# A change to a kernel

A Trainium2 kernel in raw Bass. Each change is traced through the code before it is run; then its result is given, and at the end why.

## The inputs

From the reference program:

~~~python
kernel_name = 'mk_xattn_ffn_d1_seqx_r4_3669d0'
~~~

The reference program's inputs, by name, type and shape:

~~~text
x: float32 [2, 512, 1024]
ctx_4096: float32 [2, 1024, 1024]
L0_xattn_x1_scale: float32 [1]
L0_xattn_x1_zp: float32 [1]
L0_xattn_x2_scale: float32 [1]
L0_xattn_x2_zp: float32 [1]
L0_ffn_W_base: float32 [1024, 1024]
L0_ffn_b_base: float32 [1024]
L0_ffn_W_router: float32 [8, 1024]
L0_ffn_A_stack: float32 [8, 16, 1024]
L0_ffn_B_stack: float32 [8, 1024, 16]
~~~

## The kernel

This version passes the check below. Parts that the changes do not touch are left out, as marked.

~~~python
from contextlib import ExitStack
import concourse.bass as bass
from concourse import mybir
P = 128
ALU = mybir.AluOpType
ACT = mybir.ActivationFunctionType
AX = mybir.AxisListType
F32 = mybir.dt.float32
F32R = mybir.dt.float32r
F16 = mybir.dt.float16
BF16 = mybir.dt.bfloat16
U8 = mybir.dt.uint8
I32 = mybir.dt.int32
U32 = mybir.dt.uint32
OFFSET = 1024.0
OFFSET_PAIR = 0x64006400
MIDDLE = 128.0
EPS = 1e-5
Y_SCALE = 1024.0
W_TOP = 16384.0
FLOOR = 1e-30
EXPONENT = 0x7F800000
RSQRT_SEED = float(0x5F3759DF)
SCALING = 2.0
def xattn_ffn(nc, x, ctx_kv, quant, w_t, bias, ar_t, b_t, out):
    B, S, D = x.shape
    T = B * S // P
    K = D // P
    ER = b_t.shape[0]
    EX = 8
    RANK = ER // EX
    AR = ar_t.shape[1] // K
    H = 512
    NH = D // H
    N = B * K
    WARM_UP = 24
    KEEP_WARM = (2, 5, 3)
    RING = 8
    TB = T // B
# ... lines 40 to 44 left out
    with ExitStack() as stack:
        def sb(name, shape, dt):
            return stack.enter_context(nc.sbuf_tensor(name, shape, dt))
        def sem(name):
            return stack.enter_context(nc.semaphore(name))
        xs = sb("xs", [P, T, D], F32)
        stage = sb("stage", [P, RING, D], F32)
# ... lines 52 to 58 left out
        w_lo = sb("w_lo", [P, K, D], F16)
        ar_raw = sb("ar_raw", [P, K, AR], F32)
        ar_hi = sb("ar_hi", [P, K, AR], F16)
# ... lines 62 to 67 left out
        junk = sb("junk", [P, 2, D], BF16)
# ... lines 69 to 72 left out
        ident16 = sb("ident16", [P, P], F16)
        ones16 = sb("ones16", [P, 3 * P], F16)
        ones_b = sb("ones_b", [P, P], BF16)
        diag = sb("diag", [P, 3, P], BF16)
# ... lines 77 to 83 left out
        mvy = sb("mvy", [P, T, 2], F32)
        mvx = sb("mvx", [P, T, 2], F32)
        bnx = sb("bnx", [P, T, 2, 6], F32)
        rsx = sb("rsx", [P, 5, T], F32)
        minus_half = sb("minus_half", [P, T], F32)
        root = sb("root", [P, 3, T], F32)
        peak = sb("peak", [P, 2 + K // 2], F32)
        top_w = sb("top_w", [P, 1], F32)
        power = sb("power", [P, 3], F32)
        scale = sb("scale", [P, 3], F32)
        root_scale = sb("root_scale", [P, 3], F32)
        ar_undo = sb("ar_undo", [P, 1], F32)
        q_scale = sb("q_scale", [P, T], F32)
        q_bias = sb("q_bias", [P, T], F32)
        rowsum = sb("rowsum", [P, T], F32)
        row_term = sb("row_term", [P, T], F32)
        y_scale = sb("y_scale", [P, T], F32)
        y_bias = sb("y_bias", [P, T], F32)
# ... lines 102 to 108 left out
        ps = stack.enter_context(nc.psum_tensor("ps", [P, 8, H], F32))
        (s12, d1, z2c, col_scale, col_bias, row_scale, row_shift, centre_1, minus_centre, den_scale,
         w_undo, ratio) = (con[:, i:i + 1] for i in range(12))
        def s1_bank(t):
            return 2 * (t % 2) if t < TB else 6
        def a1_bank(t):
            return 4 + t % 2 if t < TB else 3
        def low_bytes(tile):
            return tile.bitcast(U8)[:, 0:2 * D:2]
        def ar_bank(t):
            return 3 if t == 1 else 2
        COLSUM_BANK = 6
        WARM_BANK = 5
        PEAK_BANK = 4
        YT_BANKS = slice(6, 8)
        OUT_BANK = [4, 0]
        LAST_PIECES = ((0, H), (H, H + H // 2), (H + H // 2, D))
        PEAKS = 2 + K // 2
        quant_in = sem("quant_in")
        x0_half = sem("x0_half")
        x_in = [sem(f"x_in{t}") for t in range(T)]
        stage_in = [sem(f"stage_in{r}") for r in range(RING)]
        ar_in, b_in, bias_in = sem("ar_in"), sem("b_in"), sem("bias_in")
# ... lines 132 to 141 left out
        colsum_done, corr_ready = sem("colsum_done"), sem("corr_ready")
        x1_ready = sem("x1_ready")
        rows_summed = sem("rows_summed")
        peaks_act, diag_ready, peaks_done = sem("peaks_act"), sem("diag_ready"), sem("peaks_done")
        scale_ready, ar_hi_ready, ar_lo_ready = sem("scale_ready"), sem("ar_hi_ready"), sem("ar_lo_ready")
        w_hi_ready, w_lo_ready = sem("w_hi_ready"), sem("w_lo_ready")
        b_hi_ready, b_lo_ready = sem("b_hi_ready"), sem("b_lo_ready")
        y_measured, pool_step = sem("y_measured"), sem("pool_step")
        y_scaled, y_ready, y_transposed = sem("y_scaled"), sem("y_ready"), sem("y_transposed")
        first_half_hi, first_half_lo = sem("first_half_hi"), sem("first_half_lo")
        yt_hi_ready, yt_lo_ready = sem("yt_hi_ready"), sem("yt_lo_ready")
# ... lines 153 to 156 left out
        def ctx_staged(n):
            return stage_in[n % RING], 16 if n < K else 48
        def w_staged(k):
            return stage_in[k], 32
        block = stack.enter_context(nc.Block())
        @block.sync
        def _(sp):
            def load_x(t):
                sp.dma_start(xs[:, t, :], x_tiles[t]).then_inc(x_in[t], 16)
            def load_ctx(n):
                if n >= K:
                    sp.wait_ge(w_lo_ready, n - K + 1)
                sp.dma_start(stage[:, n % RING, :], ctx_tiles[n]).then_inc(stage_in[n % RING], 16)
            def load_w(k):
                sp.wait_ge(ctx_ready, k + 1)
                sp.dma_start(stage[:, k, :], w_tiles[k]).then_inc(stage_in[k], 16)
# ... lines 173 to 181 left out
            load_ctx(6)
            load_x(3)
            load_ctx(7)
            sp.dma_start(ar_raw[:, :, :].rearrange("p k c -> p (k c)"), ar_t).then_inc(ar_in, 16)
            for k in range(K):
                load_w(k)
            load_x(4)
            sp.dma_start(b_raw[:, :], b_t).then_inc(b_in, 16)
            sp.dma_start(bias_sb[:, :], bias.partition_broadcast(P)).then_inc(bias_in, 16)
            load_x(5)
            load_x(6)
# ... lines 193 to 195 left out
            for t in range(T - 1):
                sp.wait_ge(out_summed, t + 1)
                sp.dma_start(out_tiles[t], xs[:, t, :]).then_inc(stored, 16)
            for i, (start, end) in enumerate(LAST_PIECES):
# ... lines 200 to 203 left out
        def _(pool):
            def fill(tile):
                return nc.gpsimd.memset(tile.rearrange("p t d -> p (t d)").bitcast(U32), OFFSET_PAIR)
            steps = [0]
            def then(ins):
                steps[0] += 1
                ins.then_inc(pool_step, 1)
                pool.wait_ge(pool_step, steps[0])
            def inverse_roots(mv, w):
                whole, guess, part = root[:, 0, w], root[:, 1, w], root[:, 2, w]
                then(nc.gpsimd.tensor_scalar(whole, mv[:, w, 1], EPS, None, ALU.add))
                then(nc.gpsimd.tensor_tensor(guess, whole, minus_half[:, w], ALU.pow))
                then(nc.gpsimd.tensor_tensor(part, whole, guess, ALU.mult))
                then(nc.gpsimd.tensor_tensor(part, part, guess, ALU.mult))
                then(nc.gpsimd.tensor_scalar(part, part, -0.5, 1.5, ALU.mult, ALU.add))
                then(nc.gpsimd.tensor_tensor(guess, guess, part, ALU.mult))
                return guess
            def scale_x(first, last):
                w = slice(first, last)
                pool.wait_ge(x_measured, last)
                inverse = inverse_roots(mvx, w)
                then(nc.gpsimd.tensor_scalar(q_scale[:, w], inverse, inv_s[:, 0:1], None, ALU.mult))
                then(nc.gpsimd.tensor_tensor(root[:, 2, w], mvx[:, w, 0], q_scale[:, w], ALU.mult))
                nc.gpsimd.tensor_scalar(q_bias[:, w], root[:, 2, w], -1.0, prm[:, 1:2], ALU.mult,
                                        ALU.add).then_inc(x_scaled, last - first)
            def scale_y(t):
                w = slice(t, t + 1)
                pool.wait_ge(y_measured, t + 1)
                inverse = inverse_roots(mvy, w)
                then(nc.gpsimd.tensor_scalar(y_scale[:, w], inverse, Y_SCALE, None, ALU.mult))
                then(nc.gpsimd.tensor_tensor(root[:, 2, w], mvy[:, w, 0], y_scale[:, w], ALU.mult))
                nc.gpsimd.tensor_scalar(y_bias[:, w], root[:, 2, w], -1.0, None, ALU.mult).then_inc(y_scaled, 1)
            def make_y(t):
                pool.wait_ge(y_scaled, t + 1)
                if t > 0:
                    pool.wait_ge(y_transposed, t)
                nc.gpsimd.tensor_scalar(y[:, :], xs[:, t, :], y_scale[:, t:t + 1], y_bias[:, t:t + 1], ALU.mult,
                                        ALU.add).then_inc(y_ready, 1)
            nc.gpsimd.memset(ident[:, :], 0.0).then_inc(ident_ready, 1)
            pool.wait_ge(ident_ready, 1)
            nc.gpsimd.affine_select(out=ident[:, :], in_=ident[:, :], compare_op=ALU.not_equal, fill=1.0,
# ... lines 245 to 266 left out
        def _(act):
            def quantise_ctx(n):
                if n < 4:
                    act.wait_ge(a2_first_filled, n // 2 + 1)
                elif n in (4, 8):
                    act.wait_ge(a2_filled, n // 4)
                act.wait_ge(*ctx_staged(n))
                nc.scalar.activation(low_bytes(a2[:, n, :]), stage[:, n % RING, :], ACT.Identity,
                                     bias=prm[:, 3:4], scale=inv_s[:, 2:3]).then_inc(ctx_ready, 1)
            def make_corr(b):
                act.wait_ge(colsum_done, b + 1)
                nc.scalar.activation(corr[:, b, :].rearrange("p (h n) -> p h n", h=NH),
                                     ps[:, COLSUM_BANK:COLSUM_BANK + NH, :], ACT.Identity,
                                     bias=col_bias, scale=col_scale).then_inc(corr_ready, 1)
            def sum_row(t):
                act.wait_ge(x_quantised, t + 1)
                act.wait_ge(peaks_act, PEAKS)
                if t >= 2:
                    act.wait_ge(rows_summed, t - 1)
                nc.scalar.activation(junk[:, t % 2, :], a1[:, t, :], ACT.Copy, bias=-OFFSET - MIDDLE,
                                     accum_out=rowsum[:, t:t + 1]).then_inc(rows_summed, 1)
            def peaks_ar():
                act.wait_ge(ar_in, 16)
                nc.scalar.activation(junk[:, 0, :].rearrange("p (k c) -> p k c", k=K), ar_raw[:, :, 0:ER], ACT.Abs,
                                     accum_out=peak[:, 0:1]).then_inc(peaks_act, 1)
                nc.scalar.activation(junk[:, 1, 0:K * EX].rearrange("p (k c) -> p k c", k=K), ar_raw[:, :, ER:AR],
                                     ACT.Abs, accum_out=peak[:, 1:2]).then_inc(peaks_act, 1)
            def peak_of_two_w(i):
                act.wait_ge(*w_staged(2 * i))
                act.wait_ge(*w_staged(2 * i + 1))
                act.wait_ge(peaks_act, i + 2)
                nc.scalar.activation(junk[:, :, :], stage[:, 2 * i:2 * i + 2, :], ACT.Abs,
                                     accum_out=peak[:, 2 + i:3 + i]).then_inc(peaks_act, 1)
            def split_ar():
                act.wait_ge(scale_ready, 1)
                for cols, i in ((slice(0, ER), 0), (slice(ER, AR), 1)):
                    nc.scalar.activation(ar_hi[:, :, cols], ar_raw[:, :, cols], ACT.Identity,
                                         scale=scale[:, i:i + 1]).then_inc(ar_hi_ready, 1)
            def split_w(k):
                act.wait_ge(scale_ready, 1)
                nc.scalar.activation(w_hi[:, k, :], stage[:, k, :], ACT.Identity,
                                     scale=scale[:, 2:3]).then_inc(w_hi_ready, 1)
            def split_b():
                act.wait_ge(b_in, 16)
                nc.scalar.activation(b_hi[:, :], b_raw[:, :], ACT.Copy).then_inc(b_hi_ready, 1)
            def make_y(t):
                act.wait_ge(y_scaled, t + 1)
                act.wait_ge(y_transposed, t)
                nc.scalar.activation(y[:, :], xs[:, t, :], ACT.Identity, bias=y_bias[:, t:t + 1],
                                     scale=y_scale[:, t:t + 1]).then_inc(y_ready, 1)
            def split_first_yt():
                act.wait_ge(y_transposed, 1)
                for h, ready in ((0, first_half_hi), (1, yt_hi_ready)):
                    nc.scalar.activation(yt_hi[:, 0, h * K // 2:(h + 1) * K // 2, :].rearrange("p k c -> p (k c)"),
                                         ps[:, YT_BANKS.start + h, :], ACT.Copy).then_inc(ready, 1)
            def split_yt(t):
                act.wait_ge(y_transposed, t + 1)
                nc.scalar.activation(yt_hi[:, t % 2, :, :].rearrange("p (h k) c -> p h (k c)", h=2),
                                     ps[:, YT_BANKS, :], ACT.Copy).then_inc(yt_hi_ready, 1)
            def gate_weight(t):
                act.wait_ge(gate_diff, t + 1)
                nc.scalar.activation(gate[:, 1:2], gate[:, 0:1], ACT.Exp, scale=ar_undo[:, 0:1]).then_inc(gate_exp, 1)
            def split_hct(t):
                act.wait_ge(hc_transposed, t + 1)
                nc.scalar.activation(hct_hi[:, :], ps[:, ar_bank(t), 0:P], ACT.Copy).then_inc(hct_hi_ready, 1)
            act.dma_start(prm[:, :], quant.partition_broadcast(P)).then_inc(quant_in, 16)
            act.wait_ge(ones_ready, 1)
            nc.scalar.activation(gate[:, 0:1], ones16[:, 0:1], ACT.Copy)
            act.wait_ge(quant_in, 16)
            act.wait_ge(consts_ready, 1)
            for n in range(K):
                quantise_ctx(n)
            peaks_ar()
            act.wait_ge(consts_ready, 2)
            make_corr(0)
            for i in range(K // 2):
                peak_of_two_w(i)
            split_first_yt()
            for k in range(K):
                split_w(k)
            split_yt(1)
            split_ar()
            split_b()
            for n in range(K, K + 6):
                quantise_ctx(n)
            gate_weight(0)
            for n in range(K + 6, N):
# ... lines 354 to 371 left out
        def _(dve):
            steps = [0]
            def then(ins):
                steps[0] += 1
                ins.then_inc(vec_step, 1)
                dve.wait_ge(vec_step, steps[0])
            def add_corr(t):
                dve.wait_ge(x1_summed, t + 1)
                dve.wait_ge(corr_ready, t // TB + 1)
                nc.vector.tensor_tensor(xs[:, t, :], xs[:, t, :], corr[:, t // TB, :], ALU.add).then_inc(x1_ready, 1)
                dve.wait_ge(x1_ready, t + 1)
            def statistics_y(t):
                nc.vector.bn_stats(bny[:, t, 0, :], xs[:, t, 0:H])
                then(nc.vector.bn_stats(bny[:, t, 1, :], xs[:, t, H:D]))
                nc.vector.bn_aggr(mvy[:, t, :], bny[:, t, :, :].rearrange("p a b -> p (a b)")).then_inc(y_measured, 1)
            def statistics_x(t):
                dve.wait_ge(x0_half if t == 0 else x_in[t], 16)
                nc.vector.bn_stats(bnx[:, t, 0, :], xs[:, t, 0:H])
                dve.wait_ge(x_in[t], 16)
                then(nc.vector.bn_stats(bnx[:, t, 1, :], xs[:, t, H:D]))
                nc.vector.bn_aggr(mvx[:, t, :], bnx[:, t, :, :].rearrange("p a b -> p (a b)")).then_inc(x_measured, 1)
# ... lines 393 to 411 left out
            def quantise_x(t):
                if t == 4:
                    dve.wait_ge(a1_rest_filled, 1)
                dve.wait_ge(x_scaled, t + 1)
                nc.vector.tensor_scalar(low_bytes(a1[:, t, :]), xs[:, t, :], q_scale[:, t:t + 1],
                                        q_bias[:, t:t + 1], ALU.mult, ALU.add).then_inc(x_quantised, 1)
            def take_a1t(t):
                dve.wait_ge(a1_transposed, t + 1)
                if t >= 4:
                    dve.wait_ge(stage1_done, t - 3)
                nc.vector.tensor_scalar(a1_t[:, t % 4, :, :].rearrange("p k c -> p (k c)"),
                                        ps[:, a1_bank(t), :].bitcast(F16), minus_centre, None,
                                        ALU.add).then_inc(a1t_ready, 1)
            def sum_x1(t):
                dve.wait_ge(stage1_done, t + 1)
                dve.wait_ge(x_quantised, t + 1)
                nc.vector.scalar_tensor_tensor(
                    out=xs[:, t, :].rearrange("p (h n) -> p h n", h=NH),
                    in0=ps[:, s1_bank(t):s1_bank(t) + 2, :], scalar=s12,
                    in1=xs[:, t, :].rearrange("p (h n) -> p h n", h=NH),
                    op0=ALU.mult, op1=ALU.add).then_inc(x1_summed, 1)
            def spread_peaks():
                dve.wait_ge(peaks_act, PEAKS)
                then(nc.vector.tensor_reduce(top_w[:, :], peak[:, 2:PEAKS], AX.X, ALU.max))
                for i, peaks in enumerate((peak[:, 0:1], peak[:, 1:2], top_w[:, :])):
                    nc.vector.tensor_scalar(diag[:, i, :], ident16[:, :], peaks, None, ALU.mult).then_inc(diag_ready, 1)
            def make_scales():
                dve.wait_ge(peaks_done, 1)
                then(nc.vector.tensor_reduce(power[:, :], ps[:, PEAK_BANK, 0:3 * P].rearrange("p (g n) -> p g n", g=3),
                                             AX.X, ALU.max))
                then(nc.vector.tensor_scalar(power[:, :], power[:, :], FLOOR, None, ALU.max))
                then(nc.vector.tensor_scalar(power[:, :].bitcast(I32), power[:, :].bitcast(I32), EXPONENT, None,
                                             ALU.bitwise_and))
                then(nc.vector.reciprocal(root_scale[:, :], power[:, :]))
                nc.vector.tensor_scalar(scale[:, :], root_scale[:, :], W_TOP, None, ALU.mult).then_inc(scale_ready, 1)
                nc.vector.tensor_scalar(ar_undo[:, :], power[:, 1:2], 1.0 / (W_TOP * Y_SCALE), None, ALU.mult)
                then(nc.vector.tensor_scalar(ratio, root_scale[:, 0:1], 1.0 / SCALING, None, ALU.mult))
                nc.vector.tensor_scalar(w_undo, power[:, 2:3], 1.0 / (W_TOP * Y_SCALE), None, ALU.mult)
                then(nc.vector.tensor_scalar(den_scale, power[:, 2:3], ratio, None, ALU.mult))
            def split_ar():
                dve.wait_ge(ar_hi_ready, 2)
                for cols, i in ((slice(0, ER), 0), (slice(ER, AR), 1)):
                    nc.vector.scalar_tensor_tensor(out=ar_lo[:, :, cols], in0=ar_raw[:, :, cols],
                                                   scalar=scale[:, i:i + 1], in1=ar_hi[:, :, cols],
                                                   op0=ALU.mult, op1=ALU.subtract).then_inc(ar_lo_ready, 1)
            def split_w(k):
                dve.wait_ge(w_hi_ready, k + 1)
                nc.vector.scalar_tensor_tensor(out=w_lo[:, k, :], in0=stage[:, k, :], scalar=scale[:, 2:3],
                                               in1=w_hi[:, k, :], op0=ALU.mult,
                                               op1=ALU.subtract).then_inc(w_lo_ready, 1)
            def split_b():
                dve.wait_ge(b_hi_ready, 1)
                nc.vector.tensor_tensor(b_lo[:, :], b_raw[:, :], b_hi[:, :].bitcast(F32),
                                        ALU.subtract).then_inc(b_lo_ready, 1)
            def split_first_yt():
                for h, hi_ready, lo_ready in ((0, first_half_hi, first_half_lo), (1, yt_hi_ready, yt_lo_ready)):
                    part = (slice(None), 0, slice(h * K // 2, (h + 1) * K // 2))
                    dve.wait_ge(hi_ready, 1)
                    nc.vector.tensor_tensor(yt_lo[part].rearrange("p k c -> p (k c)"), ps[:, YT_BANKS.start + h, :],
                                            yt_hi[part].rearrange("p k c -> p (k c)"),
                                            ALU.subtract).then_inc(lo_ready, 1)
            def split_yt(t):
                def halves(a):
                    return a.rearrange("p (h k) c -> p h (k c)", h=2)
                dve.wait_ge(yt_hi_ready, t + 1)
                nc.vector.tensor_tensor(halves(yt_lo[:, t % 2, :, :]), ps[:, YT_BANKS, :],
                                        halves(yt_hi[:, t % 2, :, :]), ALU.subtract).then_inc(yt_lo_ready, 1)
            def gate_tile(t):
                logits = ps[:, ar_bank(t), ER:AR]
                dve.wait_ge(ar_done, t + 1)
                then(nc.vector.max(top[:, :], logits))
                nc.vector.tensor_scalar(gate[:, 0:1], top[:, 1:2], top[:, 0:1], None,
                                        ALU.subtract).then_inc(gate_diff, 1)
                then(nc.vector.max_index(top_i[:, :], top[:, :], logits))
                then(nc.vector.tensor_copy(top_f[:, :], top_i[:, :]))
                dve.wait_ge(gate_exp, t + 1)
                then(nc.vector.tensor_scalar(gate[:, 2:3], gate[:, 1:2], 1.0, den_scale, ALU.add, ALU.mult))
                then(nc.vector.reciprocal(gate[:, 3:4], gate[:, 2:3]))
                nc.vector.tensor_scalar(c1[:, :], expert[:, :], top_f[:, 0:1], gate[:, 3:4], ALU.is_equal, ALU.mult)
                then(nc.vector.tensor_scalar(gate[:, 4:5], gate[:, 1:2], gate[:, 3:4], None, ALU.mult))
                then(nc.vector.tensor_scalar(c2[:, :], expert[:, :], top_f[:, 1:2], gate[:, 4:5],
                                             ALU.is_equal, ALU.mult))
                then(nc.vector.tensor_tensor(cw[:, :], c1[:, :], c2[:, :], ALU.add))
                if t > 0:
                    dve.wait_ge(hc_transposed, t)
                nc.vector.tensor_tensor(hc[:, :].rearrange("p (e r) -> p e r", e=EX),
                                        ps[:, ar_bank(t), 0:ER].rearrange("p (e r) -> p e r", e=EX),
                                        cw[:, :].unsqueeze(2).to_broadcast([P, EX, RANK]),
                                        ALU.mult).then_inc(hc_ready, 1)
            def split_hct(t):
                dve.wait_ge(hct_hi_ready, t + 1)
                nc.vector.tensor_tensor(hct_lo[:, :], ps[:, ar_bank(t), 0:P], hct_hi[:, :].bitcast(F32),
                                        ALU.subtract).then_inc(hct_lo_ready, 1)
            def add_bias(t):
                dve.wait_ge(rows_summed, t + 1)
                then(nc.vector.tensor_scalar(row_term[:, t:t + 1], rowsum[:, t:t + 1], row_shift, row_scale,
                                             ALU.add, ALU.mult))
                dve.wait_ge(y_ready, t + 1)
                dve.wait_ge(bias_in, 16)
                nc.vector.scalar_tensor_tensor(out=xs[:, t, :], in0=xs[:, t, :], scalar=row_term[:, t:t + 1],
                                               in1=bias_sb[:, :], op0=ALU.add, op1=ALU.add).then_inc(bias_added, 1)
            def sum_out(t):
                dve.wait_ge(out_done, t + 1)
                dve.wait_ge(bias_added, t + 1)
                nc.vector.scalar_tensor_tensor(
                    out=xs[:, t, :].rearrange("p (h n) -> p h n", n=H),
                    in0=ps[:, OUT_BANK[t % 2]:OUT_BANK[t % 2] + NH, :], scalar=w_undo,
                    in1=xs[:, t, :].rearrange("p (h n) -> p h n", n=H),
                    op0=ALU.mult, op1=ALU.add).then_inc(out_summed, 1)
            nc.vector.memset(ones16[:, :], 1.0).then_inc(ones_ready, 1)
            nc.vector.memset(ones_b[:, :], 1.0).then_inc(ones_ready, 1)
            nc.vector.memset(a2[:, 0:2, :].rearrange("p t d -> p (t d)").bitcast(U32),
                             OFFSET_PAIR).then_inc(a2_first_filled, 1)
            dve.wait_ge(ident_ready, 2)
            nc.vector.tensor_copy(ident16[:, :], ident[:, :]).then_inc(ident16_ready, 1)
            for tile, first, filled in ((a1, 0, a1_filled), (a2, 2, a2_first_filled), (a1, 2, a1_filled)):
                nc.vector.memset(tile[:, first:first + 2, :].rearrange("p t d -> p (t d)").bitcast(U32),
                                 OFFSET_PAIR).then_inc(filled, 1)
            dve.wait_ge(quant_in, 16)
            nc.vector.reciprocal(inv_s[:, 0:1], prm[:, 0:1])
            nc.vector.reciprocal(inv_s[:, 2:3], prm[:, 2:3]).then_inc(consts_ready, 1)
            nc.vector.tensor_scalar(s12, prm[:, 0:1], prm[:, 2:3], None, ALU.mult)
            nc.vector.tensor_scalar(z2c, prm[:, 3:4], OFFSET, None, ALU.add)
# ... lines 535 to 554 left out
            nc.vector.tensor_copy(expert[:, :], expert_i[:, :])
            sum_x1(0)
            quantise_x(2)
            take_a1t(2)
            add_corr(0)
            statistics_y(0)
            quantise_x(3)
            sum_x1(1)
            take_a1t(3)
            sum_x1(2)
            spread_peaks()
            make_scales()
            split_first_yt()
            add_corr(1)
            statistics_y(1)
            sum_x1(3)
            for k in range(4):
                split_w(k)
            split_yt(1)
            split_ar()
            for k in range(4, K):
                split_w(k)
            add_corr(2)
            statistics_y(2)
            gate_tile(0)
# ... lines 580 to 619 left out
        def _(pe):
            def keep_warm(n):
                for _ in range(n):
                    nc.tensor.matmul(ps[:, WARM_BANK, 0:3 * P], ones16[:, 0:P], ones16[:, :], start=True, stop=True)
            def transpose_a1(t):
                pe.wait_ge(x_quantised, t + 1)
                if t == TB:
                    pe.wait_ge(x1_summed, TB)
                elif t >= 2:
                    pe.wait_ge(a1t_ready, t - 1 if t < TB else t)
                bank = ps[:, a1_bank(t), :].bitcast(F16)
                for k in range(K):
                    last = nc.tensor.transpose(bank[:, k * P:(k + 1) * P], a1[:, t, k * P:(k + 1) * P], ident16[:, :])
                last.then_inc(a1_transposed, 1)
            def column_sums(b, k):
                pe.wait_ge(ctx_ready, b * K + k + 1)
                for h in range(NH):
                    last = nc.tensor.matmul(ps[:, COLSUM_BANK + h, :], ones16[:, 0:P],
                                            a2[:, b * K + k, h * H:(h + 1) * H], start=k == 0, stop=k == K - 1)
                if k == K - 1:
                    last.then_inc(colsum_done, 1)
            def product(t, k):
                n = t // TB * K + k
                pe.wait_ge(ctx_ready, n + 1)
                for h in range(NH):
                    last = nc.tensor.matmul(ps[:, s1_bank(t) + h, :], a1_t[:, t % 4, k, :],
                                            a2[:, n, h * H:(h + 1) * H], start=k == 0, stop=k == K - 1)
                if k == K - 1:
                    last.then_inc(stage1_done, 1)
            def late_product(t):
                pe.wait_ge(a1t_ready, t + 1)
                pe.wait_ge(corr_ready, 2)
                for k in range(K):
                    product(t, k)
            def transpose_y(t):
                pe.wait_ge(y_ready, t + 1)
                bank = YT_BANKS.start
                for k in range(K):
                    last = nc.tensor.transpose(ps[:, bank + k // 4, (k % 4) * P:(k % 4 + 1) * P],
                                               y[:, k * P:(k + 1) * P], ident[:, :])
                last.then_inc(y_transposed, 1)
            def transpose_hc(t):
                pe.wait_ge(hc_ready, t + 1)
                nc.tensor.transpose(ps[:, ar_bank(t), 0:P], hc[:, :], ident[:, :]).then_inc(hc_transposed, 1)
            def narrow(t):
                dst = ps[:, ar_bank(t), 0:AR]
                p = t % 2
                for k in range(K):
                    nc.tensor.matmul(dst, yt_hi[:, p, k, :], ar_hi[:, k, :], start=k == 0, stop=False)
                    nc.tensor.matmul(dst, yt_hi[:, p, k, :], ar_lo[:, k, :], start=False, stop=False)
                    last = nc.tensor.matmul(dst, yt_lo[:, p, k, :], ar_hi[:, k, :], start=False, stop=k == K - 1)
                last.then_inc(ar_done, 1)
            def lora(t, halves=range(NH), stop=False):
                pe.wait_ge(hct_lo_ready, t + 1)
                for part, rhs in ((hct_hi, b_hi), (hct_hi, b_lo), (hct_lo, b_hi)):
                    for h in halves:
                        ins = nc.tensor.matmul(ps[:, OUT_BANK[t % 2] + h, :], part[:, :], rhs[:, h * H:(h + 1) * H],
                                               start=False, stop=stop and part is hct_lo)
                if stop:
                    ins.then_inc(out_done, 1)
            def wide(t, k, stop, halves=range(NH), parts=(0, 1, 2)):
                p = t % 2
                hi, lo = yt_hi[:, p, k, :], yt_lo[:, p, k, :]
                every = ((hi, w_hi), (hi, w_lo), (lo, w_hi))
                for i in parts:
                    part, rhs = every[i]
                    for h in halves:
                        ins = nc.tensor.matmul(ps[:, OUT_BANK[p] + h, :], part, rhs[:, k, h * H:(h + 1) * H],
                                               start=k == 0 and i == 0, stop=stop and i == 2)
                if stop:
                    ins.then_inc(out_done, 1)
# ... lines 691 to 696 left out
            keep_warm(KEEP_WARM[1])
            pe.wait_ge(ident16_ready, 1)
            transpose_a1(0)
            column_sums(0, 2)
            keep_warm(KEEP_WARM[2])
            for t in range(TB):
                pe.wait_ge(a1t_ready, t + 1)
                if t >= 2:
                    pe.wait_ge(x1_summed, t - 1)
                for k in range(K):
                    if t == TB - 1 and k == 3:
                        pe.wait_ge(diag_ready, 3)
                        nc.tensor.matmul(ps[:, PEAK_BANK, 0:3 * P], ones_b[:, :],
                                         diag[:, :, :].rearrange("p g n -> p (g n)"),
                                         start=True, stop=True).then_inc(peaks_done, 1)
                    product(t, k)
                    if t == 0 and k >= 3:
                        column_sums(0, k)
                    if t + 1 < TB and k == 4:
                        transpose_a1(t + 1)
                    if t == TB - 1 and k == 4:
                        transpose_y(0)
            for k in range(K):
                pe.wait_ge(w_hi_ready, k + 1)
                if k == 0:
                    pe.wait_ge(first_half_lo, 1)
                if k == K // 2:
                    pe.wait_ge(yt_lo_ready, 1)
                wide(0, k, False, parts=(0, 2))
            transpose_y(1)
            pe.wait_ge(x1_summed, TB)
            pe.wait_ge(yt_lo_ready, 2)
            for k in range(K):
                wide(1, k, False, parts=(0, 2))
            pe.wait_ge(ar_lo_ready, 2)
            narrow(0)
            for k in range(K):
                pe.wait_ge(w_lo_ready, k + 1)
                wide(0, k, False, parts=(1,))
            narrow(1)
            transpose_hc(0)
            for k in range(K):
                wide(1, k, False, parts=(1,))
                if k == 4:
                    pe.wait_ge(b_lo_ready, 1)
                    lora(0, stop=True)
                if k == 6:
                    transpose_y(2)
            transpose_hc(1)
            pe.wait_ge(yt_lo_ready, 3)
            for k in range(K):
                column_sums(1, k)
            lora(1, stop=True)
            for t in range(2, T - 1):
                pe.wait_ge(yt_lo_ready, t + 1)
                narrow(t)
                pe.wait_ge(out_summed, t - 1)
# ... lines 754 to 777 left out
def kernel(x, ctx_4096, L0_xattn_x1_scale, L0_xattn_x1_zp, L0_xattn_x2_scale, L0_xattn_x2_zp,
# ... lines 779 to 782 left out
    D = x.shape[-1]
# ... lines 784 to 796 left out
    args = {name: nc.dram_tensor(f"in_{name}", a.shape, mybir.dt.from_np(a.dtype), kind="ExternalInput").ap()
            for name, a in arrays.items()}
    args["out"] = nc.dram_tensor("out_dram", x.shape, F32, kind="ExternalOutput").ap()
# ... lines 800 to 803 left out
~~~

## The check

Each version is built for the chip and then run in the instruction-level simulator with its race detector on. The run must end, and the outputs must be finite and agree with the reference within bounds. A version can fail by a data race, a semaphore race, a deadlock, NaN or inf, wrong values, a read of memory that it has not written, or a refusal by the build. The simulator fills memory that was never written with NaN and refuses most reads of bytes that still belong to an earlier tile.

## Change 1, to the kernel above

~~~diff
--- before.py
+++ after.py
@@ -22,6 +22,7 @@
 EXPONENT = 0x7F800000
 RSQRT_SEED = float(0x5F3759DF)
 SCALING = 2.0
+POWER_SUM = float(268 << 23)
 def xattn_ffn(nc, x, ctx_kv, quant, w_t, bias, ar_t, b_t, out):
     B, S, D = x.shape
     T = B * S // P
@@ -87,11 +88,13 @@
         rsx = sb("rsx", [P, 5, T], F32)
         minus_half = sb("minus_half", [P, T], F32)
         root = sb("root", [P, 3, T], F32)
-        peak = sb("peak", [P, 2 + K // 2], F32)
+        peak_ar = sb("peak_ar", [P, 2], F32)
+        peak_w = sb("peak_w", [P, K], F32)
         top_w = sb("top_w", [P, 1], F32)
-        power = sb("power", [P, 3], F32)
-        scale = sb("scale", [P, 3], F32)
-        root_scale = sb("root_scale", [P, 3], F32)
+        power_ar = sb("power_ar", [P, 2], F32)
+        power_w = sb("power_w", [P, 1], F32)
+        scale_ar = sb("scale_ar", [P, 2], F32)
+        scale_w = sb("scale_w", [P, 1], F32)
         ar_undo = sb("ar_undo", [P, 1], F32)
         q_scale = sb("q_scale", [P, T], F32)
         q_bias = sb("q_bias", [P, T], F32)
@@ -119,11 +122,12 @@
             return 3 if t == 1 else 2
         COLSUM_BANK = 6
         WARM_BANK = 5
-        PEAK_BANK = 4
+        PEAK_W_BANK = 4
+        PEAK_AR_BANK = 2
         YT_BANKS = slice(6, 8)
         OUT_BANK = [4, 0]
         LAST_PIECES = ((0, H), (H, H + H // 2), (H + H // 2, D))
-        PEAKS = 2 + K // 2
+        PEAKS_W = K - 1
         quant_in = sem("quant_in")
         x0_half = sem("x0_half")
         x_in = [sem(f"x_in{t}") for t in range(T)]
@@ -142,8 +146,12 @@
         colsum_done, corr_ready = sem("colsum_done"), sem("corr_ready")
         x1_ready = sem("x1_ready")
         rows_summed = sem("rows_summed")
-        peaks_act, diag_ready, peaks_done = sem("peaks_act"), sem("diag_ready"), sem("peaks_done")
-        scale_ready, ar_hi_ready, ar_lo_ready = sem("scale_ready"), sem("ar_hi_ready"), sem("ar_lo_ready")
+        floor_set = sem("floor_set")
+        w_peaks, w_diag_ready, w_peaks_spread, w_scale_ready = (sem(n) for n in ("w_peaks", "w_diag_ready",
+                                                                              "w_peaks_spread", "w_scale_ready"))
+        ar_peaks, ar_diag_ready, ar_peaks_spread, ar_scale_ready = (
+            sem(n) for n in ("ar_peaks", "ar_diag_ready", "ar_peaks_spread", "ar_scale_ready"))
+        ar_hi_ready, ar_lo_ready = sem("ar_hi_ready"), sem("ar_lo_ready")
         w_hi_ready, w_lo_ready = sem("w_hi_ready"), sem("w_lo_ready")
         b_hi_ready, b_lo_ready = sem("b_hi_ready"), sem("b_lo_ready")
         y_measured, pool_step = sem("y_measured"), sem("pool_step")
@@ -182,9 +190,9 @@
             load_ctx(6)
             load_x(3)
             load_ctx(7)
-            sp.dma_start(ar_raw[:, :, :].rearrange("p k c -> p (k c)"), ar_t).then_inc(ar_in, 16)
             for k in range(K):
                 load_w(k)
+            sp.dma_start(ar_raw[:, :, :].rearrange("p k c -> p (k c)"), ar_t).then_inc(ar_in, 16)
             load_x(4)
             sp.dma_start(b_raw[:, :], b_t).then_inc(b_in, 16)
             sp.dma_start(bias_sb[:, :], bias.partition_broadcast(P)).then_inc(bias_in, 16)
@@ -209,6 +217,14 @@
                 steps[0] += 1
                 ins.then_inc(pool_step, 1)
                 pool.wait_ge(pool_step, steps[0])
+            def inverse_root(mv, t):
+                w = slice(t, t + 1)
+                whole, guess, part = root[:, 0, w], root[:, 1, w], root[:, 2, w]
+                then(nc.gpsimd.tensor_scalar(whole, mv[:, w, 1], EPS, None, ALU.add))
+                then(nc.gpsimd.tensor_tensor(guess, whole, minus_half[:, w], ALU.pow))
+                then(nc.gpsimd.tensor_scalar(part, whole, guess, guess, ALU.mult, ALU.mult))
+                then(nc.gpsimd.tensor_scalar(part, part, -0.5, 1.5, ALU.mult, ALU.add))
+                return guess, part
             def inverse_roots(mv, w):
                 whole, guess, part = root[:, 0, w], root[:, 1, w], root[:, 2, w]
                 then(nc.gpsimd.tensor_scalar(whole, mv[:, w, 1], EPS, None, ALU.add))
@@ -229,10 +245,10 @@
             def scale_y(t):
                 w = slice(t, t + 1)
                 pool.wait_ge(y_measured, t + 1)
-                inverse = inverse_roots(mvy, w)
-                then(nc.gpsimd.tensor_scalar(y_scale[:, w], inverse, Y_SCALE, None, ALU.mult))
-                then(nc.gpsimd.tensor_tensor(root[:, 2, w], mvy[:, w, 0], y_scale[:, w], ALU.mult))
-                nc.gpsimd.tensor_scalar(y_bias[:, w], root[:, 2, w], -1.0, None, ALU.mult).then_inc(y_scaled, 1)
+                guess, part = inverse_root(mvy, t)
+                then(nc.gpsimd.tensor_scalar(y_scale[:, w], guess, part, Y_SCALE, ALU.mult, ALU.mult))
+                nc.gpsimd.tensor_scalar(y_bias[:, w], mvy[:, w, 0], y_scale[:, w], -1.0, ALU.mult,
+                                        ALU.mult).then_inc(y_scaled, 1)
             def make_y(t):
                 pool.wait_ge(y_scaled, t + 1)
                 if t > 0:
@@ -280,32 +296,38 @@
                                      bias=col_bias, scale=col_scale).then_inc(corr_ready, 1)
             def sum_row(t):
                 act.wait_ge(x_quantised, t + 1)
-                act.wait_ge(peaks_act, PEAKS)
+                act.wait_ge(w_peaks, PEAKS_W)
+                act.wait_ge(ar_peaks, 2)
                 if t >= 2:
                     act.wait_ge(rows_summed, t - 1)
                 nc.scalar.activation(junk[:, t % 2, :], a1[:, t, :], ACT.Copy, bias=-OFFSET - MIDDLE,
                                      accum_out=rowsum[:, t:t + 1]).then_inc(rows_summed, 1)
             def peaks_ar():
                 act.wait_ge(ar_in, 16)
+                act.wait_ge(w_peaks, PEAKS_W)
                 nc.scalar.activation(junk[:, 0, :].rearrange("p (k c) -> p k c", k=K), ar_raw[:, :, 0:ER], ACT.Abs,
-                                     accum_out=peak[:, 0:1]).then_inc(peaks_act, 1)
+                                     accum_out=peak_ar[:, 0:1]).then_inc(ar_peaks, 1)
                 nc.scalar.activation(junk[:, 1, 0:K * EX].rearrange("p (k c) -> p k c", k=K), ar_raw[:, :, ER:AR],
-                                     ACT.Abs, accum_out=peak[:, 1:2]).then_inc(peaks_act, 1)
-            def peak_of_two_w(i):
-                act.wait_ge(*w_staged(2 * i))
-                act.wait_ge(*w_staged(2 * i + 1))
-                act.wait_ge(peaks_act, i + 2)
-                nc.scalar.activation(junk[:, :, :], stage[:, 2 * i:2 * i + 2, :], ACT.Abs,
-                                     accum_out=peak[:, 2 + i:3 + i]).then_inc(peaks_act, 1)
+                                     ACT.Abs, accum_out=peak_ar[:, 1:2]).then_inc(ar_peaks, 1)
+            def peak_of_first_w():
+                act.wait_ge(*w_staged(0))
+                act.wait_ge(*w_staged(1))
+                nc.scalar.activation(junk[:, :, :], stage[:, 0:2, :], ACT.Abs,
+                                     accum_out=peak_w[:, 0:1]).then_inc(w_peaks, 1)
+            def peak_of_w(k):
+                act.wait_ge(*w_staged(k))
+                act.wait_ge(w_peaks, max(k - 2, 1))
+                nc.scalar.activation(junk[:, k % 2, :], stage[:, k, :], ACT.Abs,
+                                     accum_out=peak_w[:, k - 1:k]).then_inc(w_peaks, 1)
             def split_ar():
-                act.wait_ge(scale_ready, 1)
+                act.wait_ge(ar_scale_ready, 1)
                 for cols, i in ((slice(0, ER), 0), (slice(ER, AR), 1)):
                     nc.scalar.activation(ar_hi[:, :, cols], ar_raw[:, :, cols], ACT.Identity,
-                                         scale=scale[:, i:i + 1]).then_inc(ar_hi_ready, 1)
+                                         scale=scale_ar[:, i:i + 1]).then_inc(ar_hi_ready, 1)
             def split_w(k):
-                act.wait_ge(scale_ready, 1)
+                act.wait_ge(w_scale_ready, 1)
                 nc.scalar.activation(w_hi[:, k, :], stage[:, k, :], ACT.Identity,
-                                     scale=scale[:, 2:3]).then_inc(w_hi_ready, 1)
+                                     scale=scale_w[:, 0:1]).then_inc(w_hi_ready, 1)
             def split_b():
                 act.wait_ge(b_in, 16)
                 nc.scalar.activation(b_hi[:, :], b_raw[:, :], ACT.Copy).then_inc(b_hi_ready, 1)
@@ -336,18 +358,20 @@
             act.wait_ge(consts_ready, 1)
             for n in range(K):
                 quantise_ctx(n)
-            peaks_ar()
             act.wait_ge(consts_ready, 2)
             make_corr(0)
-            for i in range(K // 2):
-                peak_of_two_w(i)
+            peak_of_first_w()
+            for k in range(2, K):
+                peak_of_w(k)
             split_first_yt()
             for k in range(K):
                 split_w(k)
             split_yt(1)
+            peaks_ar()
+            quantise_ctx(K)
             split_ar()
             split_b()
-            for n in range(K, K + 6):
+            for n in range(K + 1, K + 6):
                 quantise_ctx(n)
             gate_weight(0)
             for n in range(K + 6, N):
@@ -380,10 +404,14 @@
                 dve.wait_ge(corr_ready, t // TB + 1)
                 nc.vector.tensor_tensor(xs[:, t, :], xs[:, t, :], corr[:, t // TB, :], ALU.add).then_inc(x1_ready, 1)
                 dve.wait_ge(x1_ready, t + 1)
-            def statistics_y(t):
+            def first_half_y(t):
                 nc.vector.bn_stats(bny[:, t, 0, :], xs[:, t, 0:H])
+            def second_half_y(t):
                 then(nc.vector.bn_stats(bny[:, t, 1, :], xs[:, t, H:D]))
                 nc.vector.bn_aggr(mvy[:, t, :], bny[:, t, :, :].rearrange("p a b -> p (a b)")).then_inc(y_measured, 1)
+            def statistics_y(t):
+                first_half_y(t)
+                second_half_y(t)
             def statistics_x(t):
                 dve.wait_ge(x0_half if t == 0 else x_in[t], 16)
                 nc.vector.bn_stats(bnx[:, t, 0, :], xs[:, t, 0:H])
@@ -430,33 +458,48 @@
                     in0=ps[:, s1_bank(t):s1_bank(t) + 2, :], scalar=s12,
                     in1=xs[:, t, :].rearrange("p (h n) -> p h n", h=NH),
                     op0=ALU.mult, op1=ALU.add).then_inc(x1_summed, 1)
-            def spread_peaks():
-                dve.wait_ge(peaks_act, PEAKS)
-                then(nc.vector.tensor_reduce(top_w[:, :], peak[:, 2:PEAKS], AX.X, ALU.max))
-                for i, peaks in enumerate((peak[:, 0:1], peak[:, 1:2], top_w[:, :])):
-                    nc.vector.tensor_scalar(diag[:, i, :], ident16[:, :], peaks, None, ALU.mult).then_inc(diag_ready, 1)
-            def make_scales():
-                dve.wait_ge(peaks_done, 1)
-                then(nc.vector.tensor_reduce(power[:, :], ps[:, PEAK_BANK, 0:3 * P].rearrange("p (g n) -> p g n", g=3),
+            def spread_w_peaks():
+                dve.wait_ge(w_peaks, PEAKS_W)
+                then(nc.vector.tensor_reduce(top_w[:, :], peak_w[:, :], AX.X, ALU.max))
+                nc.vector.tensor_scalar(diag[:, 0, :], ident16[:, :], top_w[:, :], None,
+                                        ALU.mult).then_inc(w_diag_ready, 1)
+            def make_w_scale():
+                dve.wait_ge(w_peaks_spread, 1)
+                then(nc.vector.tensor_reduce(power_w[:, :], ps[:, PEAK_W_BANK, 0:P], AX.X, ALU.max))
+                then(nc.vector.tensor_scalar(power_w[:, :].bitcast(I32), power_w[:, :].bitcast(I32), EXPONENT, None,
+                                             ALU.bitwise_and))
+                nc.vector.tensor_scalar(scale_w[:, :].bitcast(I32), power_w[:, :].bitcast(I32), -1.0, POWER_SUM,
+                                        ALU.mult, ALU.add).then_inc(w_scale_ready, 1)
+            def spread_ar_peaks():
+                dve.wait_ge(ar_peaks, 2)
+                for i in range(2):
+                    nc.vector.tensor_scalar(diag[:, 1 + i, :], ident16[:, :], peak_ar[:, i:i + 1], None,
+                                            ALU.mult).then_inc(ar_diag_ready, 1)
+            def make_ar_scale():
+                dve.wait_ge(ar_peaks_spread, 1)
+                then(nc.vector.tensor_reduce(power_ar[:, :],
+                                             ps[:, PEAK_AR_BANK, 0:2 * P].rearrange("p (g n) -> p g n", g=2),
                                              AX.X, ALU.max))
-                then(nc.vector.tensor_scalar(power[:, :], power[:, :], FLOOR, None, ALU.max))
-                then(nc.vector.tensor_scalar(power[:, :].bitcast(I32), power[:, :].bitcast(I32), EXPONENT, None,
+                then(nc.vector.tensor_scalar(power_ar[:, :], power_ar[:, :], FLOOR, None, ALU.max))
+                then(nc.vector.tensor_scalar(power_ar[:, :].bitcast(I32), power_ar[:, :].bitcast(I32), EXPONENT, None,
                                              ALU.bitwise_and))
-                then(nc.vector.reciprocal(root_scale[:, :], power[:, :]))
-                nc.vector.tensor_scalar(scale[:, :], root_scale[:, :], W_TOP, None, ALU.mult).then_inc(scale_ready, 1)
-                nc.vector.tensor_scalar(ar_undo[:, :], power[:, 1:2], 1.0 / (W_TOP * Y_SCALE), None, ALU.mult)
-                then(nc.vector.tensor_scalar(ratio, root_scale[:, 0:1], 1.0 / SCALING, None, ALU.mult))
-                nc.vector.tensor_scalar(w_undo, power[:, 2:3], 1.0 / (W_TOP * Y_SCALE), None, ALU.mult)
-                then(nc.vector.tensor_scalar(den_scale, power[:, 2:3], ratio, None, ALU.mult))
+                nc.vector.tensor_scalar(scale_ar[:, :].bitcast(I32), power_ar[:, :].bitcast(I32), -1.0, POWER_SUM,
+                                        ALU.mult, ALU.add).then_inc(ar_scale_ready, 1)
+            def make_undo():
+                dve.wait_ge(ar_scale_ready, 1)
+                nc.vector.tensor_scalar(ar_undo[:, :], power_ar[:, 1:2], 1.0 / (W_TOP * Y_SCALE), None, ALU.mult)
+                nc.vector.tensor_scalar(w_undo, power_w[:, :], 1.0 / (W_TOP * Y_SCALE), None, ALU.mult)
+                then(nc.vector.tensor_scalar(ratio, scale_ar[:, 0:1], 1.0 / (W_TOP * SCALING), None, ALU.mult))
+                then(nc.vector.tensor_scalar(den_scale, power_w[:, :], ratio, None, ALU.mult))
             def split_ar():
                 dve.wait_ge(ar_hi_ready, 2)
                 for cols, i in ((slice(0, ER), 0), (slice(ER, AR), 1)):
                     nc.vector.scalar_tensor_tensor(out=ar_lo[:, :, cols], in0=ar_raw[:, :, cols],
-                                                   scalar=scale[:, i:i + 1], in1=ar_hi[:, :, cols],
+                                                   scalar=scale_ar[:, i:i + 1], in1=ar_hi[:, :, cols],
                                                    op0=ALU.mult, op1=ALU.subtract).then_inc(ar_lo_ready, 1)
             def split_w(k):
                 dve.wait_ge(w_hi_ready, k + 1)
-                nc.vector.scalar_tensor_tensor(out=w_lo[:, k, :], in0=stage[:, k, :], scalar=scale[:, 2:3],
+                nc.vector.scalar_tensor_tensor(out=w_lo[:, k, :], in0=stage[:, k, :], scalar=scale_w[:, 0:1],
                                                in1=w_hi[:, k, :], op0=ALU.mult,
                                                op1=ALU.subtract).then_inc(w_lo_ready, 1)
             def split_b():
@@ -522,6 +565,7 @@
             nc.vector.memset(ones_b[:, :], 1.0).then_inc(ones_ready, 1)
             nc.vector.memset(a2[:, 0:2, :].rearrange("p t d -> p (t d)").bitcast(U32),
                              OFFSET_PAIR).then_inc(a2_first_filled, 1)
+            nc.vector.memset(peak_w[:, PEAKS_W:K], FLOOR).then_inc(floor_set, 1)
             dve.wait_ge(ident_ready, 2)
             nc.vector.tensor_copy(ident16[:, :], ident[:, :]).then_inc(ident16_ready, 1)
             for tile, first, filled in ((a1, 0, a1_filled), (a2, 2, a2_first_filled), (a1, 2, a1_filled)):
@@ -555,25 +599,32 @@
             nc.vector.tensor_copy(expert[:, :], expert_i[:, :])
             sum_x1(0)
             quantise_x(2)
+            quantise_x(3)
             take_a1t(2)
             add_corr(0)
             statistics_y(0)
-            quantise_x(3)
+            take_a1t(3)
             sum_x1(1)
-            take_a1t(3)
+            add_corr(1)
+            first_half_y(1)
+            dve.wait_ge(floor_set, 1)
+            spread_w_peaks()
+            second_half_y(1)
+            make_w_scale()
+            split_first_yt()
             sum_x1(2)
-            spread_peaks()
-            make_scales()
-            split_first_yt()
-            add_corr(1)
-            statistics_y(1)
             sum_x1(3)
             for k in range(4):
                 split_w(k)
             split_yt(1)
+            for k in range(4, 6):
+                split_w(k)
+            spread_ar_peaks()
+            split_w(6)
+            make_ar_scale()
+            split_w(7)
             split_ar()
-            for k in range(4, K):
-                split_w(k)
+            make_undo()
             add_corr(2)
             statistics_y(2)
             gate_tile(0)
@@ -704,11 +755,6 @@
                 if t >= 2:
                     pe.wait_ge(x1_summed, t - 1)
                 for k in range(K):
-                    if t == TB - 1 and k == 3:
-                        pe.wait_ge(diag_ready, 3)
-                        nc.tensor.matmul(ps[:, PEAK_BANK, 0:3 * P], ones_b[:, :],
-                                         diag[:, :, :].rearrange("p g n -> p (g n)"),
-                                         start=True, stop=True).then_inc(peaks_done, 1)
                     product(t, k)
                     if t == 0 and k >= 3:
                         column_sums(0, k)
@@ -716,32 +762,44 @@
                         transpose_a1(t + 1)
                     if t == TB - 1 and k == 4:
                         transpose_y(0)
+            pe.wait_ge(w_diag_ready, 1)
+            nc.tensor.matmul(ps[:, PEAK_W_BANK, 0:P], ones_b[:, :], diag[:, 0, :],
+                             start=True, stop=True).then_inc(w_peaks_spread, 1)
             for k in range(K):
                 pe.wait_ge(w_hi_ready, k + 1)
+                wide(0, k, False, parts=(0,))
                 if k == 0:
                     pe.wait_ge(first_half_lo, 1)
                 if k == K // 2:
                     pe.wait_ge(yt_lo_ready, 1)
-                wide(0, k, False, parts=(0, 2))
-            transpose_y(1)
+                wide(0, k, False, parts=(2,))
+                if k == 2:
+                    transpose_y(1)
             pe.wait_ge(x1_summed, TB)
+            pe.wait_ge(yt_hi_ready, 2)
+            for k in range(K):
+                wide(1, k, False, parts=(0,))
+            pe.wait_ge(ar_diag_ready, 2)
+            nc.tensor.matmul(ps[:, PEAK_AR_BANK, 0:2 * P], ones_b[:, :],
+                             diag[:, 1:3, :].rearrange("p g n -> p (g n)"),
+                             start=True, stop=True).then_inc(ar_peaks_spread, 1)
             pe.wait_ge(yt_lo_ready, 2)
             for k in range(K):
-                wide(1, k, False, parts=(0, 2))
-            pe.wait_ge(ar_lo_ready, 2)
-            narrow(0)
+                wide(1, k, False, parts=(2,))
             for k in range(K):
                 pe.wait_ge(w_lo_ready, k + 1)
                 wide(0, k, False, parts=(1,))
+            pe.wait_ge(ar_lo_ready, 2)
+            narrow(0)
             narrow(1)
-            transpose_hc(0)
             for k in range(K):
                 wide(1, k, False, parts=(1,))
-                if k == 4:
+                if k == 3:
+                    transpose_hc(0)
+                if k == 6:
                     pe.wait_ge(b_lo_ready, 1)
                     lora(0, stop=True)
-                if k == 6:
-                    transpose_y(2)
+            transpose_y(2)
             transpose_hc(1)
             pe.wait_ge(yt_lo_ready, 3)
             for k in range(K):
~~~

### Trace

1. The hunks, in order.
- Constant `POWER_SUM = 268 << 23` is added.
- `peak`, `power`, `scale` and `root_scale` are split into AR and W buffers. `peak_w` is [P, K].
- `PEAK_BANK` 4 becomes `PEAK_W_BANK` 4 and `PEAK_AR_BANK` 2. `PEAKS_W` = 7.
- Semaphores `floor_set`, `w_*` and `ar_*` replace `peaks_act`, `diag_ready`, `peaks_done` and `scale_ready`.
- SP: the `ar_raw` load moves behind the W loads.
- Pool: `inverse_root` shortens `scale_y`.
- ACT: W peaks come first, per tile; `peaks_ar` goes behind `split_yt(1)`, and `quantise_ctx(K)` precedes `split_ar`.
- DVE: statistics are split in halves, the scale chain is split in two, and the order changes.
- PE: the peak matmuls move; `wide(0)` is split by part; `transpose_y(1)` goes inside the loop at k == 2; the narrow, lora and hc work is reordered.

2. Scale arithmetic. After the mask, `power_w` holds e<<23. The new line gives (268 − e)<<23, that is the float 2^(141−e), which equals 16384 / 2^(e−127). Does fp32 keep this exact and inside int32? All terms are small multiples of 2^23, hence exact; the floor 1e-30 has e = 27, giving 241<<23, below 2^31. The Trainium skill's VectorE page says integers are converted to fp32 and are exact only below 2^24 in general, but multiples of 2^23 with a 9-bit factor need no rounding. Values are right.

3. `peak_w` coverage. `peak_of_first_w` writes column 0, and `peak_of_w(k)` for k = 2..7 writes columns 1..6. The memset `peak_w[:, PEAKS_W:K]` writes column 7. The reduce reads 0..7 behind `wait_ge(w_peaks, 7)` and `wait_ge(floor_set, 1)`. The count is 1 + 6 = 7. Every byte has a writer.

4. `junk` reuse. k = 2 and k = 3 wait for `w_peaks` 1 (the double write). k = 4 waits for 2, which is k = 2's increment; k = 7 waits for 5, which is k = 5's. `peaks_ar` waits for 7, and `sum_row` waits for both semaphores. Closed.

5. Pool. `part = whole*guess*guess`, then 1.5 − 0.5·part, then `y_scale = guess*part*1024` and `y_bias = mean*y_scale*-1`. This is the old algebra, each step behind `then`; pointer scalars are [P, 1] F32. No fault.

6. DVE and PE order over the first tiles, with K = 8 and TB taken as 4. `transpose_a1(3)` in t = 2 needs `x_quantised` 4, and `quantise_x(3)` is now earlier. t = 3 needs `a1t_ready` 4 and `x1_summed` 2; DVE gives these in `take_a1t(3)` and `sum_x1(1)`, which need `a1_transposed` 4, given in t = 2, and of `stage1_done` only 2. `transpose_y(0)` at t = 3, k = 4 needs `statistics_y(0)`, which precedes. The W peak matmul needs `w_diag_ready`, reached after `first_half_y(1)`, with `w_peaks` supplied by ACT, which by then waits only on loads and `corr`. No cycle.

7. Bank 4. The W peak matmul writes it after `a1t_ready` 4, so `take_a1t(2)` has read it. `wide(0, 0)` overwrites it after `w_hi_ready` 1, which follows `w_scale_ready`, which follows the DVE reduce. Ordered.

8. `transpose_y(1)` at k == 2. It writes `ps[:, bank + k // 4, ...]`, banks 6 and 7. Who reads those before? ACT `split_first_yt` copies bank 6 (`first_half_hi`) and bank 7 (`yt_hi_ready`). DVE `split_first_yt` reads bank 6 and increments `first_half_lo`, then reads bank 7 and increments `yt_lo_ready`. Which of these have ended when PE issues the transposes?
- PE waits passed by then: `w_hi_ready` 1, 2, 3; `first_half_lo` 1 at k == 0; and inside `transpose_y(1)`, `y_ready` 2.
- `wait_ge(yt_lo_ready, 1)` stands at k == K // 2 = 4, two trips later.
- `w_hi_ready` 3 comes from ACT `split_w(2)`, behind ACT's two copies on its FIFO queue, so the ACT reads are covered.
- `first_half_lo` 1 covers only the DVE read of bank 6. The DVE read of bank 7 is the next instruction on that queue.

9. Could `y_ready` 2 bring the missing order? Pool's `make_y(1)` waits for `y_scaled` 2 and `y_transposed` 1; `scale_y(1)` waits for `y_measured` 2, incremented by `second_half_y(1)`. In the DVE list `second_half_y(1)` stands before `make_w_scale()` and `split_first_yt()`. So the chain carries only DVE work before the bank 7 read. ACT's printed list has no `make_y` between `split_first_yt` and `split_w(2)`, and its own wait would be the same `y_scaled`. Pool's call list is left out; its printed helpers contain no wait on `yt_lo_ready`.

10. Could `w_hi_ready` carry it? ACT's `split_w` waits for `w_scale_ready`, incremented in `make_w_scale`, again before DVE's `split_first_yt`. ACT waits for nothing from the DVE bank 7 read. So the DVE read of `ps[:, 7, :]` for `yt_lo` and the PE write of bank 7 for y tile 1 have no edge. In the old code the transpose stood after the loop and thus after `yt_lo_ready` 1. The PSUM page says two engines on one bank and quadrant are not arbitrated by hardware, so this is a genuine conflict, not only an order of values. Three ACT splits usually leave time for the read, but timing is no order.

11. Remaining places, AR path. Bank 2 is written by the AR peak matmul after `x1_summed` 4, so `sum_x1(3)` has read it; `narrow(0)` waits for `ar_lo_ready` 2, behind the reduce. `wide(1)` into banks 0 and 1 also follows `x1_summed` 4. `split_yt(1)` on ACT needs `y_transposed` 2, given inside the loop at k == 2; PE there needs only `w_hi_ready` 3. `quantise_ctx(8)` needs `stage_in[0]` 48, loaded after `w_lo_ready` 1, which DVE gives before any AR wait. No deadlock.

12. Tail. `transpose_y(2)` follows the wait for `yt_lo_ready` 2, and `column_sums(1, k)` follows `yt_lo_ready` 3. `transpose_hc(0)` waits for `hc_ready` 1; `gate_weight(0)` comes after contexts up to 13, which need `w_lo_ready` 6, given before the gate. `make_undo` orders `ratio` before `den_scale` with `then`. Nothing further.

13. Weighing. Operands, counts and values hold, and no cycle appears. One fault stands: at k == 2 PE rewrites bank 7 with only the first half's `first_half_lo` waited for, while DVE's read of the second half is unordered. The detector is expected to report the PSUM access pair between the DVE `yt_lo` subtraction and the PE transpose. The forecast is a data race.

Verdict before the run: it fails with a data race (chance of passing: 8 in 100).

### Result

The version failed with a data race.

~~~text
PsumBankConflict: PSUM bank conflict (core 0): PE WRITE(ps) and the earlier DVE READ(ps) both use PSUM bank 7, partitions 0-31, and nothing orders them: the earlier instruction is DVE instruction #74 and engine PE is only synchronized with DVE instructions through #73.
Prior Instruction I-686 : DVE TensorTensor wait:S[yt_hi_ready]>=1 out=[dt.float16@yt_lo_set+512:[[2048, 128], [1, 512]]] in=[dt.float32@ps_set+3584:[[4096, 128], [1, 512]], dt.float16@yt_hi_set+512:[[2048, 128], [1, 512]]] op=AluOpType.subtract  update:S[yt_lo_ready]++1
Current Instruction I-1352 :  PE Matmult out=[dt.float32@ps_set+3584:[[4096, 128], [1, 128]]] in=[dt.float32@ident_set:[[128, 128], [1, 128]], dt.float32@y_set+512:[[1024, 128], [1, 128]]] start_tensor_calc=True stop_tensor_calc=True is_transpose=True tile_size=(128, 128) tile_position=(0, 0) 
~~~

## Trying a fix

Step 8 found this: the TensorTensor reading `ps_set+3584` (bank 7) is DVE instruction #74, which increments `yt_lo_ready`; PE, having waited only for `first_half_lo`, is synchronized through #73. I-1352 belongs to `transpose_y(1)`. The `yt_lo_ready` wait must come before it, at `k == 2`.

~~~diff
--- before.py
+++ after.py
@@ -771,5 +771,5 @@
                 if k == 0:
                     pe.wait_ge(first_half_lo, 1)
-                if k == K // 2:
+                if k == 2:
                     pe.wait_ge(yt_lo_ready, 1)
                 wide(0, k, False, parts=(2,))
~~~

The wait now covers the bank 7 read before `transpose_y(1)` and still covers the second-half use of `yt_lo` from k = 4. DVE's `split_first_yt` needs only the W peak matmul, issued before this loop, and ACT's copies, so no cycle arises. The second `yt_lo_ready` increment needs `y_transposed` 2, hence follows the wait. The remaining risk is a fault in the reordered AR or gate work, or one resting on left-out lines. Chance of passing: 87 in 100.

The patched version passed the check.

The pass confirms the cure. The patched version was not run on a chip. At `k == 2` the two `parts=(2,)` matmuls, which need only the first half, also wait; directly before `transpose_y(1)` spares them. "must", "at `k == 2`": an earlier trip would do too. "waited only for `first_half_lo`": PE also waited for `w_hi_ready` and `y_ready`.

## Why change 1 failed

The PSUM page of the Trainium skill gives the rule: accesses by two engines to one bank and quadrant need an order, and hardware does not arbitrate. Before the change `transpose_y(1)` stood after the loop, behind the `yt_lo_ready` wait. If the two overlapped, a chip would raise `PSUM_COLLISION`, and later transposed data could reach `yt_lo`.

The trace in hindsight. The forecast of the trace was right. Step 8 decided it; steps 9 and 10 ruled out `y_ready` and `w_hi_ready` as substitutes. Step 9 rested partly on Pool's left-out call list and step 6 on TB = 4; the message settles that no hidden edge existed. The pass of the patched version supports steps 2 to 7, 11 and 12 on the simulator, whose lines it leaves alone. Three clauses are off, without bearing on the forecast. Step 9 says of ACT's `make_y` that "its own wait would be the same `y_scaled`", but it also waits for `y_transposed`, as Pool's does. Step 1 says that `root_scale` is split into AR and W buffers, but the diff removes it, and `ratio` now reads `scale_ar`. Step 11 says that PE at k == 2 "needs only `w_hi_ready` 3", but it also needed `first_half_lo` 1 and `y_ready` 2, as step 8 lists, and in the patched version `yt_lo_ready` 1.

To carry over. When a PSUM overwrite is moved ahead of a wait, check that a wait before its new place covers, directly or through other waits, the last access by another engine to each bank and quadrant it writes, not only to the first.
